# A change to a kernel

A Trainium2 kernel in raw Bass. Each change is traced through the code before it is run; then its result is given, and at the end why.

## The inputs

From the reference program:

~~~python
kernel_name = 'mk_flamingo_gated_d1_seqx_r8_ed53b6'
~~~

The reference program's inputs, by name, type and shape:

~~~text
x: float32 [32, 64, 256]
ctx_2048: float32 [32, 64, 256]
mask_BxS2_bk0: bool [32, 64]
g_xattn: float32 [1]
g_ffn: float32 [1]
L0_ffn_gate_w: float32 [16, 256]
L0_ffn_w1: float32 [16, 352, 256]
L0_ffn_w2: float32 [16, 256, 176]
L0_ffn_shared_w1: float32 [704, 256]
L0_ffn_shared_w2: float32 [256, 352]
~~~

## The kernel

This version passes the check below. Parts that the changes do not touch are left out, as marked.

~~~python
from contextlib import ExitStack
import concourse.bass as bass
from concourse import mybir
B, S, M, D = 32, 64, 64, 256
P = 128
N = B * S
T = N // P
BT = P // S
KC = D // P
G = 4
NGRP = T // G
GT = G * P
E, I, TOPK = 16, 176, 6
IC = 2
IR = I // IC
SI = 352
SC = -(-SI // P)
W1C = KC * 2 * I
ROW = D + E
U = 8
R = 4
ST = (TOPK * N + E * (P - 1)) // P
SW = -(-ST // U) * U
EPS = 1e-5
MASKED = -1e30 * D ** 0.5
# ... lines 26 to 32 stand in the diff
def sparse_block(nc, x, ctx_n, ctx_t, mask, gates, gate_w, w1, w1s, w2, w2s, consts, sel, out):
    f32, f32r, f16 = mybir.dt.float32, mybir.dt.float32r, mybir.dt.float16
    u8, i32, u32 = mybir.dt.uint8, mybir.dt.int32, mybir.dt.uint32
    ALU, ACT, AX = mybir.AluOpType, mybir.ActivationFunctionType, mybir.AxisListType
    rows_dram = nc.dram_tensor("rows_dram", (N + P, ROW), f32, kind="Internal").ap()
    sums = [nc.dram_tensor(f"sum_{k}", (N + P, D), f32, kind="Internal").ap() for k in "xy"]
    with ExitStack() as stack:
        def sem(name):
            return stack.enter_context(nc.semaphore(name))
        def allocator(s):
            return lambda name, shape, dt=f32: s.enter_context(nc.sbuf_tensor(name, shape, dt))
        sb = allocator(stack)
        W1h, W1l = sb("W1h", [P, E, KC, 2 * I], f32r), sb("W1l", [P, E, KC, 2 * I], f32r)
        const = sb("const", [P, C_END])
        gates_in, gate_tanh, half_tanh = sb("gates_in", [P, 2]), sb("gate_tanh", [P, 2]), sb("half_tanh", [P, 1])
        rows = sb("rows", [P, G, ROW])
        xTh, xTl = sb("xTh", [P, KC * GT], f32r), sb("xTl", [P, KC * GT], f32r)
        y = sb("y", [P, G, D])
        chosen = sb("chosen", [P, T, E], f16)
# ... lines 52 to 55 left out
        ones, zeros16 = sb("ones", [P, P], f16), sb("zeros16", [P, (T + 1) * E], f16)
        tiles_of, expert_of = sb("tiles_of", [P, E]), sb("expert_of", [P, 2])
        prefix = sb("prefix", [P, 2, 8 + E])
        wide = sb("wide", [P, 2, T * E])
        base = sb("base", [P, 2, E])
        places = sb("places", [P, T, 8])
        place_bits = sb("place_bits", [P, 3, T * 8], i32)
        tile_no, slot_no = sb("tile_no", [P, T, 8], f16), sb("slot_no", [P, T, 8], f16)
        first = ExitStack()
        sb = allocator(first)
# ... lines 66 to 71 stand in the diff
        Gh, Gl = gate_parts_r[:, :, 0, :], gate_parts_r[:, :, 1, :]
        raw_gate = sb("raw_gate", [P, KC, E])
        mask_words = sb("mask_words", [BT, T, P // 4], i32)
        mask_in = mask_words[:, :, :].bitcast(u8)
        any_valid, selector = sb("any_valid", [BT, T]), sb("selector", [BT, P])
# ... lines 77 to 87 stand in the diff
        act_s = sb("act_s", [P, 2, GT])
        hsh, hsl = sb("hsh", [P, SC, GT], f32r), sb("hsl", [P, SC, GT], f32r)
        zero = sb("zero", [P, ROW])
        first.close()
        HOT_BYTES = 2 * HOT * TOPK * (P + 2 * SW)
        hot = ExitStack()
        sb = allocator(hot)
        hot_slot = sb("hot_slot", [P, HOT, P, TOPK], f16)
        hot_tile01 = sb("hot_tile01", [P, HOT, SW, TOPK], f16)
        hot_tile = sb("hot_tile", [P, HOT, SW, TOPK], f16)
        hot.close()
        later = ExitStack()
        sb = allocator(later)
# ... lines 101 to 108 stand in the diff
        part = sb("part", [P, NGRP, 2, G, D])
        last.close()
        bank = stack.enter_context(nc.psum_tensor("bank", [P, 8, 512], f32))
        xnT_ps = bank[:, 0:2, :].rearrange("p b (t c n) -> p (b t) c n", t=2, c=KC)
        read_ps = bank[:, 0:2, :].rearrange("p b (t n) -> p (b t) n", t=2)
        score_ps = bank[:, 2, :].rearrange("p (t n) -> p t n", t=G)
        x2T_ps = [bank[:, b, :].rearrange("p (t c n) -> p t c n", t=2, c=KC) for b in (7, 3)]
        logit_ps = bank[:, 3, 0:G * 2 * E].rearrange("p (t q e) -> p t q e", t=G, q=2)
        outs_ps = [bank[:, b, :].rearrange("p (t n) -> p t n", t=2) for b in (3, 6)]
        gate_ps, up_ps = [bank[:, 4, :], bank[:, 6, :]], [bank[:, 5, :], bank[:, 7, :]]
        valid_ps = bank[:, 7, 0:T]
        rank_ps = bank[:, 0, 0:(T + 1) * E].rearrange("p (t e) -> p t e", e=E)
        inverse_ps = bank[:, 1, 0:SW]
        expert_ps = bank[0:1, 2, 0:P]
        gT_ps, gu_ps, hT_ps, y_ps = bank[:, 0:2, :], bank[:, 2:4, :], bank[:, 4:6, :], bank[:, 6:8, :]
# ... lines 124 to 136 stand in the diff
        rstd_made = [sem("rstd_made"), sem("rstd2_made")]
        shift_made = sem("shift_made")
        xn_made, xnT_done, xnT_made = sem("xn_made"), sem("xnT_done"), sem("xnT_made")
        scored, max_made, exp_made = sem("scored"), sem("max_made"), sem("exp_made")
        probsT_done, probsT_made, readout_done = sem("probsT_done"), sem("probsT_made"), sem("readout_done")
        x2n_made = sem("x2n_made")
        x2T_done, xTh_made, xTl_made = sem("x2T_done"), sem("xTh_made"), sem("xTl_made")
        logits_done, logits_shifted, route_exp, weights_made = (
            sem("logits_done"), sem("logits_shifted"), sem("route_exp"), sem("weights_made"))
        s_up_done, s_tanh_made, s_act_made, s_high_made, s_low_made, s_last_low_made = (
            sem("s_up_done"), sem("s_tanh_made"), sem("s_act_made"), sem("s_high_made"), sem("s_low_made"),
            sem("s_last_low_made"))
        s_down_done, s_out_made = sem("s_down_done"), sem("s_out_made")
        ranked, places_made = sem("ranked"), sem("places_made")
        hot_made, hot_scaled, hot_used = (
            sem("hot_made"), sem("hot_scaled"), sem("hot_used"))
        ids_made, expert_counted, expert_turned, expert_made = (
            sem("ids_made"), sem("expert_counted"), sem("expert_turned"), sem("expert_made"))
        vector_step, pool_step = sem("vector_step"), sem("pool_step")
        gathered = [sem(f"gathered_{k}") for k in range(R)]
        scattered = [sem(f"scattered_{k}") for k in range(R)]
        c_xT_done, c_xTh_made, c_xTl_made = sem("c_xT_done"), sem("c_xTh_made"), sem("c_xTl_made")
        c_up_done, c_tanh_made, c_gated_made, c_hidden_made = (
            sem("c_up_done"), sem("c_tanh_made"), sem("c_gated_made"), sem("c_hidden_made"))
        c_hT_done, c_hTh_made, c_hTl_made, c_down_done, c_y_made = (
            sem("c_hT_done"), sem("c_hTh_made"), sem("c_hTl_made"), sem("c_down_done"), sem("c_y_made"))
        parts_in = [sem(f"parts_in_{g}") for g in range(NGRP)]
        summed, out_stored = sem("summed"), sem("out_stored")
        block = stack.enter_context(nc.Block())
        identity = const[:, C_IDENT:C_IDENT + P]
        def wait(eng, s, value):
            if not (isinstance(value, int) and value <= 0):
                eng.wait_ge(s, value)
        def groups(eng, body):
            body(0)
            with eng.Fori(1, NGRP - 2) as n:
                body(n)
            body(NGRP - 2, front=False)
# ... lines 175 to 188 left out
        def turn_experts(eng, i, before):
            turns_made[0] += 1
            regs = [eng.alloc_register(f"expert_{turns_made[0]}_{q}") for q in range(before + U)]
            eng.load(regs, tile_expert[0:1, bass.ds(i * U - before, len(regs))])
            return {q - before: bass.RuntimeValue.of_register_unchecked(reg, min_val=0, max_val=E - 1)
                    for q, reg in enumerate(regs)}
        def high2(act, q):
            act.wait_ge(raw2_in[q % RAW2], 16 * (q // RAW2 + 1))
            nc.scalar.copy(W2h[:, 2 * q:2 * q + 2, :, :].rearrange("p e c n -> p (e c n)"),
                           raw2[:, q % RAW2, :, :].rearrange("p e n -> p (e n)")).then_inc(high2_made, 1)
        def low2(eng, engine, q):
            eng.wait_ge(high2_made, q + 1)
            at = slice(2 * q, 2 * q + 2)
            engine.tensor_tensor(W2l[:, at, :, :].rearrange("p e c n -> p (e c n)"),
                                 raw2[:, q % RAW2, :, :].rearrange("p e n -> p (e n)"),
                                 W2h[:, at, :, :].bitcast(f32).rearrange("p e c n -> p (e c n)"),
                                 ALU.subtract).then_inc(low2_made[q in BY_POOL2], 1)
# ... lines 206 to 211 left out
        def _(sp):
            def load_x(g):
                wait(sp, moments_made[0], g)
                wait(sp, x2_stored, (g - 1) * 16)
                wait(sp, x2n_made, g - 1)
                sp.dma_start(x_in[:, g % 2, :, :],
                             x[bass.ds(g * GT, GT), :].rearrange("(t p) d -> p t d", p=P)).then_inc(x_arrived, 16)
            def load_ctx(g):
                wait(sp, moments_made[1], g)
                sp.dma_start(ctxT_in[:, :, :, :], ctx_t[:, bass.ds(g * G, G), :, :]).then_inc(ctx_arrived, 16)
                sp.dma_start(ctx_in[:, :, :], ctx_n[bass.ds(g * GT, GT), :].rearrange("(t p) d -> p t d", p=P)
                             ).then_inc(ctx_arrived, 16)
            def load_piece(k, src, cols, made):
                wait(sp, low_made, made)
                sp.dma_start(raw[:, k, 0:cols], src).then_inc(raw_in[k], 16)
            def store_x2(g):
# ... lines 228 to 241 stand in the diff
                sp.dma_start(dst, src).then_inc(consts_in, 16)
            load_ctx(0)
            load_x(1)
            load_piece(0, w1s[:, 0, :], 2 * SI, 0)
            load_piece(1, w1s[:, 1, :], 2 * SI, 0)
            load_piece(2, w2s[:, :], SC * D, 0)
            for k in range(3):
                load_piece((3 + k) % 4, w1[k, :, :], W1C, k)
            sp.wait_ge(zero_made, 1)
            sp.dma_start(rows_dram[N:N + P, :], zero[:, :]).then_inc(pads_stored, 16)
            for total in sums:
# ... lines 253 to 258 stand in the diff
                    load_x(n + 2)
# ... lines 260 to 283 stand in the diff
                for a in range(2):
                    sp.dma_start(part[:, g, a, :, :],
                                 sums[a][g * GT:(g + 1) * GT, :].rearrange("(t p) d -> p t d", p=P)
                                 ).then_inc(parts_in[g], 16)
            for g in range(NGRP):
                sp.wait_ge(summed, g + 1)
                sp.dma_start(out[g * GT:(g + 1) * GT, :].rearrange("(t p) d -> p t d", p=P),
                             part[:, g, 0, :, :]).then_inc(out_stored, 16)
            sp.wait_ge(out_stored, 16 * NGRP)
        @block.tensor
        def _(pe):
# ... lines 295 to 298 left out
            def transpose_xn(g):
                pe.wait_ge(xn_made, g + 1)
                wait(pe, moments_made[1], g)
                for t in range(G):
                    for c in range(KC):
                        end = nc.tensor.transpose(xnT_ps[:, t, c, :], xn[:, t, c * P:(c + 1) * P], identity)
                end.then_inc(xnT_done, 1)
            def scores(g):
                pe.wait_ge(ctx_arrived, g * 32 + 32)
                pe.wait_ge(xnT_made, g + 1)
                for t in range(G):
                    nc.tensor.matmul(score_ps[:, t, :], selector_r[:, :],
                                     bias[:, bass.ds(g * G + t, 1), :].rearrange("b t m -> b (t m)"),
                                     start=True, stop=False)
                    for c in range(KC):
                        end = nc.tensor.matmul(score_ps[:, t, :], xnT[:, t, c, :], ctxT_in[:, t, c, :],
                                               start=False, stop=c == KC - 1)
                end.then_inc(scored, 1)
            def transpose_probs(g):
                pe.wait_ge(exp_made, g + 1)
                for t in range(G):
                    end = nc.tensor.transpose(score_ps[:, t, :], probs[:, t, :], identity)
                end.then_inc(probsT_done, 1)
            def readout(g):
                pe.wait_ge(probsT_made, g + 1)
                for t in range(G):
                    end = nc.tensor.matmul(read_ps[:, t, :], probsT[:, t, :], ctx_in[:, t, :], start=True, stop=True)
                end.then_inc(readout_done, 1)
            def transpose_x2n(g, h):
                pe.wait_ge(x2n_made, g + 1)
                wait(pe, logits_shifted, g)
                wait(pe, s_act_made, 3 * g - 1)
                for t in range(2):
                    for c in range(KC):
                        end = nc.tensor.transpose(x2T_ps[h][:, t, c, :], rows[:, 2 * h + t, c * P:(c + 1) * P], identity)
                end.then_inc(x2T_done, 1)
            def logits(g):
                pe.wait_ge(xTl_made, 2 * g + 2)
                wait(pe, s_out_made, 2 * g - 1)
# ... lines 338 to 342 left out
            def shared_up(g, c, parts=(0, 1)):
                pe.wait_ge(xTl_made, 2 * g + 2)
                if c == 1:
                    wait(pe, s_out_made, 2 * g)
                wait(pe, s_act_made, 3 * g + c - 1)
# ... lines 348 to 356 left out
            def shared_down(g, h, rows_read):
# ... lines 358 to 369 left out
                end.then_inc(s_down_done, 1)
# ... lines 371 to 381 left out
            def body(n, front=True):
# ... lines 383 to 388 left out
                if front:
# ... lines 390 to 392 left out
                if front:
# ... lines 394 to 402 left out
            n = NGRP - 1
# ... lines 404 to 407 left out
            pe.wait_ge(weights_made, NGRP)
            nc.tensor.matmul(bank[:, 0, 0:(T + 1) * E], ones[:, :], zeros16[:, :], start=True, stop=False)
            nc.tensor.matmul(bank[:, 0, 0:T * E], tri[:, :], chosen[:, :, :].rearrange("p t e -> p (t e)"),
                             start=False, stop=False)
            for t in range(T):
                later_tiles = chosen[:, t:t + 1, :].to_broadcast([P, T - t, E])
                end = nc.tensor.matmul(rank_ps[:, t + 1:T + 1, :], ones[:, :], later_tiles,
                                       start=False, stop=t == T - 1)
            end.then_inc(ranked, 1)
# ... lines 417 to 423 stand in the diff
                end.then_inc(hot_used, 1)
                if t == 1:
                    shared_down(n, 1, 2 * NGRP)
# ... lines 427 to 430 left out
            def step(j, k, i, experts):
                static = isinstance(j, int)
                def transpose_rows(j1, k1, i1):
                    pe.wait_ge(gathered[k1], i1 * 16 + 16)
                    wait(pe, c_xTl_made, j1 - 1)
                    for c in range(KC):
                        end = nc.tensor.transpose(gT_ps[:, k1 % 2, c * P:(c + 1) * P],
                                                  rows[:, k1 % R, c * P:(c + 1) * P], identity)
# ... lines 439 to 443 left out
                if not static or j < ST:
                    e = experts[k]
                    pe.wait_ge(c_xTl_made, j + 1)
                    wait(pe, c_hidden_made, j - 1)
                    for c in range(KC):
                        at = slice((k % 2) * 2 * P + c * P, (k % 2) * 2 * P + (c + 1) * P)
                        end = split_product(gu_ps[:, k % 2, 0:2 * I], xTh[:, at], xTl[:, at],
                                            W1h[:, bass.ds(e, 1), c, :].rearrange("p e n -> p (e n)"),
                                            W1l[:, bass.ds(e, 1), c, :].rearrange("p e n -> p (e n)"),
                                            c == 0, c == KC - 1)
                    end.then_inc(c_up_done, 1)
                if static and j == 1:
                    pe.wait_ge(low2_made[False], E // 2 - len(BY_POOL2))
                    pe.wait_ge(low2_made[True], len(BY_POOL2))
                if (not static) or 1 <= j <= ST:
                    k1 = (k - 1) % R
                    pe.wait_ge(c_hidden_made, j)
                    wait(pe, c_hTl_made, j - 2)
                    for c in range(IC):
                        end = nc.tensor.transpose(hT_ps[0:IR, k1 % 2, c * P:(c + 1) * P],
                                                  hidden[:, k1 % 2, c * IR:(c + 1) * IR], identity)
                    end.then_inc(c_hT_done, 1)
                if (not static) or 2 <= j <= ST + 1:
# ... lines 467 to 469 left out
                    wait(pe, c_y_made, j - 3)
                    for c in range(IC):
                        end = split_product(y_ps[:, k2 % 2, 0:D], hTh[:, k2 % 2, c, :], hTl[:, k2 % 2, c, :],
                                            W2h[:, bass.ds(e, 1), c, :].rearrange("p e n -> p (e n)"),
                                            W2l[:, bass.ds(e, 1), c, :].rearrange("p e n -> p (e n)"),
                                            c == 0, c == IC - 1)
# ... lines 476 to 478 left out
            pe.wait_ge(s_out_made, 2 * NGRP)
            slot_tiles(pe, step, lambda i: turn_experts(pe, i, 0 if isinstance(i, int) and i == 0 else R))
        @block.scalar
        def _(act):
# ... lines 483 to 492 left out
            def exp_scores(g):
                act.wait_ge(max_made, g + 1)
                for t in range(G):
                    end = nc.scalar.activation(probs[:, t, :], score_ps[:, t, :], ACT.Exp, bias=small[:, 1, t:t + 1],
                                               scale=D ** -0.5, accum_out=small[:, 2, t:t + 1])
                end.then_inc(exp_made, 1)
            def copy_probsT(g):
                act.wait_ge(probsT_done, g + 1)
                nc.scalar.copy(probsT[:, :, :].rearrange("p t n -> p (t n)"), bank[:, 2, :]).then_inc(probsT_made, 1)
            def high_x2n(g, h):
                act.wait_ge(x2T_done, 2 * g + h + 1)
                nc.scalar.copy(xTh[:, :].rearrange("p (c t n) -> p t c n", c=KC, t=G)[:, 2 * h:2 * h + 2, :, :],
                               x2T_ps[h]).then_inc(xTh_made, 1)
            def exp_logits(g):
                act.wait_ge(logits_shifted, g + 1)
                nc.scalar.activation(router[:, 0, :, :], router[:, 1, :, :], ACT.Exp).then_inc(route_exp, 1)
            def shared_tanh(g, c):
                act.wait_ge(s_up_done, 3 * g + c + 1)
                if c == 0:
                    wait(act, s_last_low_made, g)
                else:
                    wait(act, s_low_made, 2 * g + c - 1)
# ... lines 515 to 517 left out
            def shared_high(g, c):
                act.wait_ge(s_act_made, 3 * g + c + 1)
                if c == 0:
                    wait(act, s_down_done, 2 * g)
                r = srows(c)
                nc.scalar.copy(hsh[0:r, c, :], act_s[0:r, c % 2, :]).then_inc(s_high_made, 1)
            def shared_out(g, h):
                act.wait_ge(s_down_done, 2 * g + h + 1)
                wait(act, shared_stored[h], g * 16)
# ... lines 527 to 530 left out
            def high_expert(e, k, value):
                high(k, W1h[:, bass.ds(e, 1), :, :].rearrange("p e c n -> p (e c n)"), W1C, value)
# ... lines 533 to 541 left out
            high(2, W2sh[:, :, :].rearrange("p c n -> p (c n)"), SC * D, 16)
            norm_x(1)
            copy_xnT(1)
            high_expert(0, 3, 16)
            def body(n, front=True):
                def expert(k):
                    high_expert(n * 4 + 4 + k, (3 + k) % 4, n * 16 + (32 if k == 0 else 48))
# ... lines 549 to 555 stand in the diff
                shared_tanh(n, 1)
# ... lines 557 to 562 stand in the diff
                high_x2n(n + 1, 1)
                shared_high(n, 2)
                expert(2)
                if front:
# ... lines 567 to 577 left out
            n = NGRP - 1
            shared_tanh(n, 0)
            shared_high(n, 0)
            exp_logits(n)
# ... lines 582 to 584 left out
            def scale_hot(t):
                act.wait_ge(hot_made, t + 1)
                if t >= HOT:
                    act.wait_ge(hot_used, t - HOT + 1)
# ... lines 589 to 606 stand in the diff
                def high_rows(j1, k1):
                    act.wait_ge(c_xT_done, j1 + 1)
                    nc.scalar.copy(xTh[:, (k1 % 2) * 2 * P:(k1 % 2 + 1) * 2 * P], gT_ps[:, k1 % 2, 0:2 * P]
# ... lines 610 to 618 left out
                if (not static) or 1 <= j <= ST:
                    act.wait_ge(c_hT_done, j)
                    nc.scalar.copy(hTh[:, (k - 1) % 2, :, :], hT_ps[0:IR, (k - 1) % 2, 0:IC * P].rearrange(
                        "p (c n) -> p c n", c=IC)).then_inc(c_hTh_made, 1)
                if (not static) or 2 <= j <= ST + 1:
                    k2 = (k - 2) % R
                    act.wait_ge(c_down_done, j - 1)
                    wait(act, scattered[k2], (i * (U // R) + (k - 2) // R) * 16)
                    nc.scalar.copy(y[:, k2, :], y_ps[:, k2 % 2, 0:D]).then_inc(c_y_made, 1)
            act.wait_ge(shared_stored[0], 16 * NGRP)
            act.wait_ge(shared_stored[1], 16 * NGRP)
            slot_tiles(act, step)
        @block.vector
        def _(dve):
            def chained(ins, value):
                ins.then_inc(vector_step, 1)
                dve.wait_ge(vector_step, value)
            def chain_over():
                dve.sem_clear(vector_step)
            def x_tile(g, t):
                return x_in[:, bass.ds(g % 2, 1), t, :].rearrange("p g d -> p (g d)")
            def moments_of(k, g):
                first = 2 if k else 1
                for t in range(G):
                    end = nc.vector.bn_stats(stats[:, k, t, :],
                                             x_tile(g, t))
                chained(end, first)
                for t in range(G):
                    end = nc.vector.bn_aggr(moments[:, k, t, :], stats[:, k, t, :])
                end.then_inc(moments_made[k], 1)
                chain_over()
            def rstd_here(g, k):
                n = newton[:, k, :, :]
                dve.wait_ge(moments_made[k], g + 1)
                chained(nc.vector.tensor_scalar(n[:, 0, :], moments[:, k, :, 1], EPS, None, ALU.add), 1)
                nc.vector.tensor_scalar(n[:, 1, :], n[:, 0, :], -0.5, None, ALU.mult)
                chained(nc.vector.tensor_scalar(n[:, 2, :].bitcast(i32), n[:, 0, :].bitcast(i32), -0.5,
                                                float(0x5f3759df), ALU.mult, ALU.add), 2)
                for q, (src, dst) in enumerate(((2, 5), (5, 6), (6, 7))):
                    chained(nc.vector.tensor_tensor(n[:, 3, :], n[:, src, :], n[:, src, :], ALU.mult), 3 + 3 * q)
                    chained(nc.vector.tensor_tensor(n[:, 4, :], n[:, 3, :], n[:, 1, :], ALU.mult), 4 + 3 * q)
# ... lines 660 to 665 left out
            def norm(g, k, dst):
                dve.wait_ge(rstd_made[k], g + 1)
                for t in range(G):
                    end = nc.vector.tensor_scalar(dst[:, t, 0:D],
                                                  x_tile(g, t),
                                                  moments[:, k, t, 0:1], newton[:, k, 7, t:t + 1],
                                                  ALU.subtract, ALU.mult)
                return end
            def norm_x(g):
                norm(g, 0, xn).then_inc(xn_made, 1)
            def score_max(g):
                dve.wait_ge(scored, g + 1)
                chained(nc.vector.tensor_reduce(out=small[:, 0, :], in_=score_ps, axis=AX.X, op=ALU.max), 1)
                nc.vector.tensor_scalar(small[:, 1, :], small[:, 0, :], -(D ** -0.5), None, ALU.mult
                                        ).then_inc(max_made, 1)
                chain_over()
            def attend(g):
                dve.wait_ge(exp_made, g + 1)
                chained(nc.vector.reciprocal(small[:, 3, :], small[:, 2, :]), 1)
                chained(nc.vector.tensor_tensor(small[:, 4, :], small[:, 3, :], valid_gate[:, bass.ds(g * G, G)],
                                                ALU.mult), 2)
                chain_over()
                dve.wait_ge(readout_done, g + 1)
                for t in range(G):
                    xt = x_tile(g, t)
                    end = nc.vector.scalar_tensor_tensor(out=xt, in0=read_ps[:, t, :], scalar=small[:, 4, t:t + 1],
                                                         in1=xt, op0=ALU.mult, op1=ALU.add)
                chained(end, 1)
            def norm_x2(g):
                wait(dve, rows_stored, g * 16)
                norm(g, 1, rows).then_inc(x2n_made, 1)
            def low_x2n(g, h):
                dve.wait_ge(xTh_made, 2 * g + h + 1)
                view = [a.rearrange("p (c t n) -> p t c n", c=KC, t=G)[:, 2 * h:2 * h + 2, :, :]
# ... lines 700 to 704 left out
            def route(g):
                dve.wait_ge(logits_done, g + 1)
                chained(nc.vector.tensor_copy(router[:, 0, :, :], logit_ps[:, :, 1, :]), 1)
                chained(nc.vector.tensor_tensor(router[:, 2, :, :], logit_ps[:, :, 0, :], router[:, 0, :, :], ALU.add), 2)
                chained(nc.vector.tensor_reduce(out=rsmall[:, 0, :], in_=router[:, 2, :, :], axis=AX.X, op=ALU.max), 3)
                nc.vector.tensor_tensor(router[:, 1, :, :], router[:, 2, :, :],
                                        rsmall[:, 0, :].unsqueeze(2).to_broadcast([P, G, E]), ALU.subtract
                                        ).then_inc(logits_shifted, 1)
                dve.wait_ge(route_exp, g + 1)
                chained(nc.vector.tensor_reduce(out=rsmall[:, 1, :], in_=router[:, 0, :, :], axis=AX.X, op=ALU.add), 4)
                chained(nc.vector.reciprocal(rsmall[:, 2, :], rsmall[:, 1, :]), 5)
                chained(nc.vector.tensor_tensor(router[:, 1, :, :], router[:, 0, :, :],
                                                rsmall[:, 2, :].unsqueeze(2).to_broadcast([P, G, E]), ALU.mult), 6)
                for t in range(G):
                    end = nc.vector.max(out=top8[:, t, :], in_=router[:, 1, t, :])
                chained(end, 7)
                chained(nc.vector.memset(top8[:, :, TOPK:8], -1.0), 8)
                for t in range(G):
                    end = nc.vector.match_replace(out=router[:, 2, t, :], in_to_replace=top8[:, t, :],
                                                  in_values=router[:, 1, t, :], imm_value=-1.0)
# ... lines 725 to 730 stand in the diff
            def shared_act(g, c):
                r = srows(c)
                a = act_s[0:r, c % 2, :]
                dve.wait_ge(s_tanh_made, 3 * g + c + 1)
                chained(nc.vector.scalar_tensor_tensor(out=a, in0=a, scalar=1.0, in1=gate_ps[c % 2][0:r, :],
                                                       op0=ALU.add, op1=ALU.mult), 1)
                nc.vector.scalar_tensor_tensor(out=a, in0=a, scalar=half_tanh[0:r, :], in1=up_ps[c % 2][0:r, :],
                                               op0=ALU.mult, op1=ALU.mult).then_inc(s_act_made, 1)
                chain_over()
            def one_hots(t):
                if t >= HOT:
                    dve.wait_ge(hot_used, t - HOT + 1)
                for of, number, width in ((hot_slot, slot_no, P), (hot_tile01, tile_no, SW)):
# ... lines 744 to 749 stand in the diff
            dve.wait_ge(x_arrived, 16)
            moments_of(0, 0)
            rstd_here(0, 0)
            norm_x(0)
            def make_bias(tiles):
                nc.vector.tensor_scalar(bias[:, tiles, :], mask_in[:, tiles, :], 1.0, -MASKED, ALU.subtract, ALU.mult
# ... lines 756 to 763 left out
            moments_of(0, 1)
            score_max(0)
            dve.wait_ge(gates_made, 1)
            nc.vector.tensor_scalar(half_tanh[:, :], gate_tanh[:, 1:2], 0.5, None, ALU.mult)
            dve.wait_ge(valid_spread, 1)
            nc.vector.tensor_scalar(valid_gate[:, :], valid_ps, gate_tanh[:, 0:1], None, ALU.mult
                                    ).then_inc(valid_made, 1)
            nc.vector.memset(zero[:, :], 0.0).then_inc(zero_made, 1)
            make_bias(slice(G, T))
            nc.vector.tensor_copy(iotas[:, :, :],
                                  const[:, C_IOTA:C_IOTA + P].unsqueeze(2).to_broadcast([P, P, TOPK]))
            nc.vector.tensor_copy(tri[:, :], const[:, C_TRI:C_TRI + P])
# ... lines 776 to 779 left out
            moments_of(1, 0)
            rstd_here(0, 1)
            norm_x2(0)
# ... lines 783 to 797 stand in the diff
                shared_low(dve, nc.vector, n, 2)
                if front:
                    score_max(n + 2)
# ... lines 801 to 804 left out
            n = NGRP - 1
            shared_act(n, 0)
            route(n)
            shared_act(n, 1)
            dve.wait_ge(ranked, 1)
            over = wide[:, 0, :].rearrange("p (e k) -> p e k", e=E)
            chained(nc.vector.tensor_tensor(over, rank_ps[:, T, :].unsqueeze(2).to_broadcast([P, E, T]),
                                            const[:, C_K128:C_K128 + T].unsqueeze(1).to_broadcast([P, E, T]),
# ... lines 813 to 815 left out
            for q in range(4):
                d = 1 << q
                chained(nc.vector.tensor_tensor(prefix[:, (q + 1) % 2, 8:], prefix[:, q % 2, 8:],
                                                prefix[:, q % 2, 8 - d:8 + E - d], ALU.add), 4 + q)
            chained(nc.vector.tensor_tensor(base[:, 0, :], prefix[:, 0, 8:], tiles_of[:, :], ALU.subtract), 8)
            chained(nc.vector.tensor_scalar(base[:, 1, :], base[:, 0, :], float(P), 1.0, ALU.mult, ALU.add), 9)
            w0, w1_ = (wide[:, q, :].rearrange("p (t e) -> p t e", e=E) for q in range(2))
            chained(nc.vector.tensor_tensor(w0, rank_ps[:, 0:T, :],
                                            base[:, 1, :].unsqueeze(1).to_broadcast([P, T, E]), ALU.add), 10)
            chained(nc.vector.tensor_tensor(w1_, w0, chosen[:, :, :], ALU.mult), 11)
            for t in range(T):
# ... lines 827 to 836 left out
            chain_over()
            shared_act(n, 2)
            shared_low(dve, nc.vector, n, 2)
            dve.wait_ge(places_made, 1)
# ... lines 841 to 848 stand in the diff
                    chained(nc.vector.tensor_reduce(out=expert_of[:, 0:1], in_=prefix[:, 1, 8:], axis=AX.X,
                                                    op=ALU.add), 2)
                    nc.vector.tensor_scalar(expert_of[:, 1:2], expert_of[:, 0:1], float(E - 1), None, ALU.min
                                            ).then_inc(expert_counted, 1)
                    chain_over()
            dve.wait_ge(hot_used, T)
            chained(nc.vector.tensor_scalar(wide[:, 0, 0:SW], inverse_ps, 0.0, const[:, C_PAD:C_PAD + 1],
                                            ALU.is_equal, ALU.mult), 1)
            nc.vector.scalar_tensor_tensor(out=slot_ids[:, :], in0=inverse_ps, scalar=-1.0, in1=wide[:, 0, 0:SW],
                                           op0=ALU.add, op1=ALU.add).then_inc(ids_made, 1)
            chain_over()
# ... lines 860 to 866 stand in the diff
                static = isinstance(j, int)
                def low_rows(j1, k1):
                    dve.wait_ge(c_xTh_made, j1 + 1)
# ... lines 870 to 876 left out
                if not static or j < ST:
# ... lines 878 to 880 left out
                    nc.vector.scalar_tensor_tensor(out=g, in0=g, scalar=1.0, in1=gu_ps[:, k % 2, 0:I],
                                                   op0=ALU.add, op1=ALU.mult).then_inc(c_gated_made, 1)
                    dve.wait_ge(c_gated_made, j + 1)
                    nc.vector.scalar_tensor_tensor(out=hidden[:, k % 2, :], in0=g, scalar=rows[:, k % R, bass.ds(e + D, 1)],
                                                   in1=gu_ps[:, k % 2, I:2 * I], op0=ALU.mult, op1=ALU.mult
# ... lines 886 to 888 left out
                if (not static) or 2 <= j <= ST + 1:
                    wait(dve, scattered[(k - 2) % R], (i * (U // R) + (k - 2) // R) * 16)
                if (not static) or 1 <= j <= ST:
                    k1 = (k - 1) % 2
                    dve.wait_ge(c_hTh_made, j)
                    nc.vector.tensor_tensor(hTl[:, k1, :, :], hT_ps[0:IR, k1, 0:IC * P].rearrange("p (c n) -> p c n", c=IC),
# ... lines 895 to 899 left out
            for g in range(NGRP):
# ... lines 901 to 904 left out
        def _(pool):
            def rstd(g):
                n = newton[:, 0, :, :]
                step = [0]
                def chained(ins):
                    step[0] += 1
                    ins.then_inc(pool_step, 1)
                    pool.wait_ge(pool_step, step[0])
                pool.wait_ge(moments_made[0], g + 1)
                chained(nc.gpsimd.tensor_tensor(n[:, 0, :], moments[:, 0, :, 1], eps[:, :], ALU.add))
                nc.gpsimd.tensor_scalar(n[:, 1, :], n[:, 0, :], -0.5, None, ALU.mult)
                chained(nc.gpsimd.tensor_scalar(n[:, 2, :].bitcast(i32), n[:, 0, :].bitcast(i32), -0.5,
                                                float(0x5f3759df), ALU.mult, ALU.add))
                for src, dst in ((2, 5), (5, 6), (6, 7)):
                    chained(nc.gpsimd.tensor_tensor(n[:, 3, :], n[:, src, :], n[:, src, :], ALU.mult))
                    chained(nc.gpsimd.tensor_tensor(n[:, 4, :], n[:, 3, :], n[:, 1, :], ALU.mult))
# ... lines 921 to 924 left out
                nc.gpsimd.tensor_scalar(shift[:, :], n[:, 3, :], -1.0, None, ALU.mult).then_inc(shift_made, 1)
# ... lines 926 to 929 left out
            def low_expert(e, k, value):
                low(W1l[:, bass.ds(e, 1), :, :].rearrange("p e c n -> p (e c n)"), k,
                    W1h[:, bass.ds(e, 1), :, :].bitcast(f32).rearrange("p e c n -> p (e c n)"), W1C, value)
# ... lines 933 to 938 left out
            low(W2sl[:, :, :].rearrange("p c n -> p (c n)"), 2, W2sh[:, :, :].bitcast(f32).rearrange("p c n -> p (c n)"),
                SC * D, 3)
            for k in range(4):
                low_expert(k, (3 + k) % 4, 4 + k)
            def body(n, front=True):
                def expert(k):
                    low_expert(n * 4 + 4 + k, (3 + k) % 4, n * 4 + 8 + k)
                if front:
# ... lines 947 to 954 left out
            for c in range(2):
                shared_low(pool, nc.gpsimd, NGRP - 1, c)
            for q in BY_POOL2:
                low2(pool, nc.gpsimd, q)
            def no_wait_in_dma():
                pool.sem_inc(dma_allowed, 1)
            def gather(j, k):
                pool.wait_ge(gather_ids_made, j + 1)
                no_wait_in_dma()
                nc.gpsimd.indirect_dma_start(
                    out=rows[:, k, :], out_offset=None, in_=rows_dram,
                    in_offset=bass.IndirectOffsetOnAxis(ap=gather_ids[:, k:k + 1], axis=0),
                    bounds_check=N + P - 1).then_inc(gathered[k], 16)
            def step(j, k, i, experts):
# ... lines 969 to 972 left out
                if not static or j + AHEAD < ST:
                    wait(pool, c_hidden_made, j)
                    gather(j + AHEAD, (k + AHEAD) % R)
                if not static or j >= 3:
                    k3 = (k - 3) % R
                    wait(pool, scattered[(k - 5) % R], (i * (U // R) + (k - 5) // R + 1) * 16)
# ... lines 979 to 981 left out
                    nc.gpsimd.indirect_dma_start(
                        out=sums[k3 % 2], out_offset=bass.IndirectOffsetOnAxis(ap=scatter_ids[:, k3:k3 + 1], axis=0),
                        in_=y[:, k3, :], in_offset=None, bounds_check=N + P - 1,
                        compute_op=ALU.add).then_inc(scattered[k3], 16)
# ... lines 986 to 991 stand in the diff
            slot_tiles(pool, step)
def kernel(x, ctx_2048, mask_BxS2_bk0, g_xattn, g_ffn, L0_ffn_gate_w, L0_ffn_w1, L0_ffn_w2,
           L0_ffn_shared_w1, L0_ffn_shared_w2):
# ... lines 995 to 998 left out
    x, ctx = np.asarray(x).reshape(N, D), np.asarray(ctx_2048).reshape(N, D)
    ctx_t = c(ctx.reshape(T, P, KC, P).transpose(3, 0, 2, 1))
    mask = np.zeros((BT, T, P), np.uint8)
    bits = np.asarray(mask_BxS2_bk0).view(np.uint8).reshape(T, BT, M)
# ... lines 1003 to 1006 left out
    gate_w = c(np.asarray(L0_ffn_gate_w).T.reshape(KC, P, E).transpose(1, 0, 2))
    w1 = c(np.asarray(L0_ffn_w1).reshape(E, 2 * I, KC, P).transpose(0, 3, 2, 1).reshape(E, P, W1C))
    w1s = c(np.asarray(L0_ffn_shared_w1).reshape(2 * SI, KC, P).transpose(2, 1, 0))
    w2 = c(np.asarray(L0_ffn_w2).reshape(E, D, IC, IR).transpose(3, 0, 2, 1).reshape(IR, E, IC * D))
    w2s = np.concatenate([np.asarray(L0_ffn_shared_w2).T, np.zeros((SC * P - SI, D), f)])
    w2s = c(w2s.reshape(SC, P, D).transpose(1, 0, 2).reshape(P, SC * D))
# ... lines 1013 to 1017 left out
    consts[:, C_K128:C_K128 + T] = P * np.arange(T)[None, :]
    consts[:, C_ID1:C_ID1 + T] = P * np.arange(T)[None, :] + n[:, None] + 1
    consts[:, C_PAD] = N + 1 + n
    sel = c(np.repeat(np.eye(BT, dtype=f), S, axis=1))
    arrays = {"x": x, "ctx_n": ctx, "ctx_t": ctx_t, "mask": mask, "gates": gates, "gate_w": gate_w,
              "w1": w1, "w1s": w1s, "w2": w2, "w2s": w2s, "consts": consts, "sel": sel}
# ... lines 1024 to 1026 left out
    out = nc.dram_tensor("out", (N, D), mybir.dt.float32, kind="ExternalOutput").ap()
    sparse_block(nc, out=out, **args)
    r = run_bass_kernel_spmd(nc, [{"in_" + k: c(a) for k, a in arrays.items()}], core_ids=[0])
    return r.results[0]["out"].reshape(B, S, D)
~~~

## The check

Each version is built for the chip and then run in the instruction-level simulator with its race detector on. The run must end, and the outputs must be finite and agree with the reference within bounds. A version can fail by a data race, a semaphore race, a deadlock, NaN or inf, wrong values, a read of memory that it has not written, or a refusal by the build. The simulator fills memory that was never written with NaN and refuses most reads of bytes that still belong to an earlier tile. The race detector takes semaphore waits and drains, with what follows from them, as order. Queue order serves between TensorE's matmuls and transposes, except in the row-tile case below; on another engine it does not order a compute instruction's write after an earlier compute instruction's read, whatever the distance. It also counts as data races, when nothing orders them, two engines on one PSUM bank and 32-partition quadrant, reads included; two matmuls from different row tiles of one tiling mode into one bank and quadrant; and two Pool instructions in which different Q7 cores both read or both write the same 16 partitions, the cores being counted from each operand's start partition. A wait on an engine's compute instruction covers its earlier compute instructions. Most reads of SBUF or PSUM bytes last written under another tensor's name are refused, padding included.

## Change 1, to the kernel above

~~~diff
--- before.py
+++ after.py
@@ -26,7 +26,7 @@
 AHEAD = 3
 C_IDENT, C_IOTA, C_TRI, C_K128, C_ID1, C_PAD, C_END = 0, 128, 256, 384, 400, 416, 417
 RAW2 = 3
-BY_POOL2 = (1, 3, 5)
+BY_POOL2 = (0, 1, 2, 3)
 HOT = 4
 def srows(c):
     return min(P, SI - c * P)
@@ -66,6 +66,8 @@
         RAWC = max(W1C, SC * D)
         raw = sb("raw", [P, 4, RAWC])
         ctx_in, ctxT_in = sb("ctx_in", [P, G, D]), sb("ctxT_in", [P, G, KC, P])
+        xn, xnT = sb("xn", [P, G, D]), sb("xnT", [P, G, KC, P])
+        probs, probsT = sb("probs", [P, G, P]), sb("probsT", [P, G, P])
         W1sh, W1sl = sb("W1sh", [P, KC, 2 * SI], f32r), sb("W1sl", [P, KC, 2 * SI], f32r)
         W2sh, W2sl = sb("W2sh", [P, SC, D], f32r), sb("W2sl", [P, SC, D], f32r)
         gate_parts_r = sb("gate_parts_r", [P, KC, 2, E], f32r)
@@ -77,11 +79,9 @@
         bias, selector_r = sb("bias", [BT, T, P], f32r), sb("selector_r", [BT, P], f32r)
         valid_gate = sb("valid_gate", [P, T])
         x_in = sb("x_in", [P, 2, G, D])
-        xn, xnT = sb("xn", [P, G, D]), sb("xnT", [P, G, KC, P])
         stats, moments = sb("stats", [P, 2, G, 6]), sb("moments", [P, 2, G, 2])
         newton, eps, shift = sb("newton", [P, 2, 8, G]), sb("eps", [P, G]), sb("shift", [P, G])
         small = sb("small", [P, 8, G])
-        probs, probsT = sb("probs", [P, G, P]), sb("probsT", [P, G, P])
         router = sb("router", [P, 3, G, E])
         rsmall = sb("rsmall", [P, 4, G])
         top8 = sb("top8", [P, G, 8])
@@ -101,8 +101,8 @@
         gated, hidden = sb("gated", [P, 2, I]), sb("hidden", [P, 2, I])
         hTh, hTl = sb("hTh", [IR, 2, IC, P], f32r), sb("hTl", [IR, 2, IC, P], f32r)
         sb("hot_rest", [P, HOT_BYTES // 4 - 4 * I - 4 * IC * P])
+        raw2 = sb("raw2", [IR, RAW2, 2, IC * D])
         W2h, W2l = sb("W2h", [IR, E, IC, D], f32r), sb("W2l", [IR, E, IC, D], f32r)
-        raw2 = sb("raw2", [IR, RAW2, 2, IC * D])
         later.close()
         last = ExitStack()
         sb = allocator(last)
@@ -124,13 +124,15 @@
         consts_in, x_arrived, ctx_arrived = sem("consts_in"), sem("x_arrived"), sem("ctx_arrived")
         raw_in = [sem(f"raw_in_{k}") for k in range(4)]
         raw2_in = [sem(f"raw2_in_{k}") for k in range(RAW2)]
-        x2_stored, rows_stored, pads_stored = sem("x2_stored"), sem("rows_stored"), sem("pads_stored")
+        x2_stored, rows_stored, weights_stored, pads_stored = (
+            sem("x2_stored"), sem("rows_stored"), sem("weights_stored"), sem("pads_stored"))
         shared_stored = [sem("shared_stored_0"), sem("shared_stored_1")]
         gates_made, valid_reduced, valid_spread, valid_made, bias_made, routing_consts, zero_made, gate_parts = (
             sem("gates_made"), sem("valid_reduced"), sem("valid_spread"), sem("valid_made"), sem("bias_made"),
             sem("routing_consts"), sem("zero_made"), sem("gate_parts"))
         high_made, low_made = sem("high_made"), sem("low_made")
         gather_ids_made, scatter_ids_made = sem("gather_ids_made"), sem("scatter_ids_made")
+        x_seen = sem("x_seen")
         dma_allowed = sem("dma_allowed")
         high2_made, low2_made = sem("high2_made"), [sem("low2_by_vector"), sem("low2_by_pool")]
         moments_made = [sem("moments_made"), sem("moments2_made")]
@@ -228,14 +230,26 @@
                 sp.wait_ge(moments_made[1], g + 1)
                 sp.dma_start(sums[0][bass.ds(g * GT, GT), :].rearrange("(t p) d -> p t d", p=P),
                              x_in[:, g % 2, :, :]).then_inc(x2_stored, 16)
-            def store_rows(g):
+            def store_x2n(g):
+                sp.wait_ge(x2n_made, g + 1)
+                sp.dma_start(rows_dram[bass.ds(g * GT, GT), 0:D].rearrange("(t p) d -> p t d", p=P),
+                             rows[:, :, 0:D]).then_inc(rows_stored, 16)
+            def store_weights(g):
                 sp.wait_ge(weights_made, g + 1)
-                sp.dma_start(rows_dram[bass.ds(g * GT, GT), :].rearrange("(t p) d -> p t d", p=P),
-                             rows[:, :, :]).then_inc(rows_stored, 16)
+                sp.dma_start(rows_dram[bass.ds(g * GT, GT), D:ROW].rearrange("(t p) d -> p t d", p=P),
+                             rows[:, :, D:ROW]).then_inc(weights_stored, 16)
             def store_shared(g, h):
                 sp.wait_ge(s_out_made, 2 * g + h + 1)
                 sp.dma_start(sums[1][bass.ds(g * GT + h * 2 * P, 2 * P), :].rearrange("(t p) d -> p t d", p=P),
                              y[:, 2 * h:2 * h + 2, :]).then_inc(shared_stored[h], 16)
+            def second_weights(pieces):
+                sp.wait_ge(moments_made[1], NGRP)
+                for q in pieces:
+                    if q >= RAW2:
+                        before = q - RAW2
+                        pool = before in BY_POOL2
+                        sp.wait_ge(low2_made[pool], sum((p in BY_POOL2) == pool for p in range(before + 1)))
+                    sp.dma_start(raw2[:, q % RAW2, :, :], w2[:, 2 * q:2 * q + 2, :]).then_inc(raw2_in[q % RAW2], 16)
             load_x(0)
             for dst, src in ((const[:, :], consts), (mask_words[:, :, :], mask), (selector[:, :], sel),
                              (gates_in[:, :], gates), (raw_gate[:, :, :], gate_w)):
@@ -253,6 +267,7 @@
                 sp.dma_start(total[N:N + P, :], zero[:, 0:D]).then_inc(pads_stored, 16)
             load_ctx(1)
             store_x2(0)
+            store_x2n(0)
             load_piece(2, w1[3, :, :], W1C, 3)
             def body(n):
                 if n + 2 < NGRP:
@@ -260,24 +275,20 @@
                 for k in range(4):
                     sp.wait_ge(low_made, n * 4 + 4 + k)
                     sp.dma_start(raw[:, (3 + k) % 4, 0:W1C], w1[n * 4 + 4 + k, :, :]).then_inc(raw_in[(3 + k) % 4], 16)
-                store_rows(n)
                 store_x2(n + 1)
                 if n + 2 < NGRP:
                     load_ctx(n + 2)
+                store_x2n(n + 1)
+                store_weights(n)
                 store_shared(n, 0)
                 store_shared(n, 1)
             for n in range(NGRP - 1):
                 body(n)
-            store_rows(3)
+            second_weights(range(RAW2))
+            store_weights(NGRP - 1)
             store_shared(3, 0)
             store_shared(3, 1)
-            sp.wait_ge(s_down_done, 2 * NGRP)
-            for q in range(E // 2):
-                if q >= RAW2:
-                    before = q - RAW2
-                    pool = before in BY_POOL2
-                    sp.wait_ge(low2_made[pool], sum((p in BY_POOL2) == pool for p in range(before + 1)))
-                sp.dma_start(raw2[:, q % RAW2, :, :], w2[:, 2 * q:2 * q + 2, :]).then_inc(raw2_in[q % RAW2], 16)
+            second_weights(range(RAW2, E // 2))
             for k in range(R):
                 sp.wait_ge(scattered[k], 16 * len(range(k, ST, R)))
             for g in range(NGRP):
@@ -417,7 +428,10 @@
             shared_up(n, 2)
             shared_down(n, 0, 2 * NGRP)
             for t in range(T):
-                pe.wait_ge(hot_scaled, t + 1)
+                if t % 2:
+                    pe.wait_ge(hot_made, t + 1)
+                else:
+                    pe.wait_ge(hot_scaled, t // 2 + 1)
                 for r in range(TOPK):
                     end = nc.tensor.matmul(inverse_ps, hot_slot[:, t % HOT, :, r], hot_tile[:, t % HOT, :, r],
                                            start=t == 0 and r == 0, stop=t == T - 1 and r == TOPK - 1)
@@ -549,7 +563,6 @@
                 shared_tanh(n, 0)
                 copy_probsT(n + 1)
                 shared_high(n, 0)
-                exp_logits(n)
                 expert(0)
                 if front:
                     norm_x(n + 2)
@@ -557,6 +570,7 @@
                 expert(1)
                 shared_tanh(n, 2)
                 shared_high(n, 1)
+                exp_logits(n)
                 if front:
                     copy_xnT(n + 2)
                 high_x2n(n + 1, 0)
@@ -589,18 +603,16 @@
                 nc.scalar.activation(hot_tile[:, t % HOT, :, :], hot_tile01[:, t % HOT, :, :], ACT.Copy,
                                      scale=const[:, C_ID1 + t:C_ID1 + t + 1]).then_inc(hot_scaled, 1)
             scale_hot(0)
-            scale_hot(1)
             shared_out(n, 0)
             scale_hot(2)
             shared_out(n, 1)
-            for t in range(3, T):
+            for t in range(4, T, 2):
                 scale_hot(t)
                 if t == 6:
                     act.wait_ge(expert_turned, 1)
                     nc.scalar.copy(tile_expert[:, :], expert_ps[:, 0:SW]).then_inc(expert_made, 1)
-                if t >= 6 and t % 2 == 0:
-                    high2(act, t // 2 - 3)
-            for q in range(T // 2 - 3, E // 2):
+                high2(act, t // 2 - 2)
+            for q in range(T // 2 - 2, E // 2):
                 high2(act, q)
             def step(j, k, i, experts):
                 static = isinstance(j, int)
@@ -725,6 +737,7 @@
                 chained(end, 9)
                 now = chosen[:, bass.ds(g * G, G), :]
                 chained(nc.vector.tensor_scalar(now, router[:, 2, :, :], 0.0, None, ALU.is_lt), 10)
+                wait(dve, weights_stored, g * 16)
                 nc.vector.scalar_tensor_tensor(out=rows[:, :, D:ROW], in0=router[:, 1, :, :], scalar=half_tanh[:, :],
                                                in1=now, op0=ALU.mult, op1=ALU.mult).then_inc(weights_made, 1)
                 chain_over()
@@ -744,6 +757,11 @@
                     end = nc.vector.tensor_tensor(of[:, t % HOT, :, :], iotas[:, 0:width, :],
                                                   number[:, t, 0:TOPK].unsqueeze(1).to_broadcast([P, width, TOPK]),
                                                   ALU.is_equal)
+                if t % 2:
+                    chained(end, 1)
+                    end = nc.vector.tensor_scalar(hot_tile[:, t % HOT, :, :], hot_tile01[:, t % HOT, :, :],
+                                                  const[:, C_ID1 + t:C_ID1 + t + 1], None, ALU.mult)
+                    chain_over()
                 end.then_inc(hot_made, 1)
             def ids(ring, j1, k1, made):
                 nc.vector.tensor_copy(ring[:, k1:k1 + 1], slot_ids[:, bass.ds(j1, 1)]).then_inc(made, 1)
@@ -783,15 +801,15 @@
             def body(n, front=True):
                 if front:
                     dve.wait_ge(x_arrived, n * 16 + 48)
+                    dve.sem_inc(x_seen, 1)
+                    moments_of(0, n + 2)
                 shared_act(n, 0)
-                if front:
-                    moments_of(0, n + 2)
-                route(n)
                 attend(n + 1)
                 moments_of(1, n + 1)
                 rstd_here(n + 1, 1)
                 norm_x2(n + 1)
                 shared_act(n, 1)
+                route(n)
                 shared_act(n, 2)
                 low_x2n(n + 1, 0)
                 low_x2n(n + 1, 1)
@@ -841,8 +859,6 @@
             dve.wait_ge(low_made, 3 + E)
             for t in range(T):
                 one_hots(t)
-                if t in (9, 13):
-                    low2(dve, nc.vector, (t - 9) // 2)
                 if t == 1:
                     chained(nc.vector.tensor_scalar(prefix[:, 1, 8:], prefix[:, 0, 8:], const[:, C_ID1:C_ID1 + 1],
                                                     None, ALU.is_lt), 1)
@@ -860,7 +876,7 @@
             dve.wait_ge(ids_made, 1)
             for q in range(AHEAD + 1):
                 ids(gather_ids, q, q, gather_ids_made)
-            for q in (4, 6, 7):
+            for q in range(len(BY_POOL2), E // 2):
                 low2(dve, nc.vector, q)
             dve.wait_ge(expert_made, 1)
             def step(j, k, i, experts):
@@ -986,6 +1002,7 @@
             pool.wait_ge(ids_made, 1)
             pool.wait_ge(pads_stored, 16 * 3)
             pool.wait_ge(rows_stored, 16 * NGRP)
+            pool.wait_ge(weights_stored, 16 * NGRP)
             pool.wait_ge(x2_stored, 16 * NGRP)
             for h in range(2):
                 pool.wait_ge(shared_stored[h], 16 * NGRP)
~~~

### Trace

1. The diff, hunk by hunk:
- `BY_POOL2` becomes (0,1,2,3).
- `xn, xnT, probs, probsT` move ahead of `W1sh`; `raw2` moves ahead of `W2h`.
- New semaphores `weights_stored` and `x_seen`.
- `store_rows` splits into `store_x2n` (columns 0:D) and `store_weights` (D:ROW). `second_weights` waits on `moments_made[1]` instead of `s_down_done`.
- PE waits `hot_made` for odd t and `hot_scaled` t//2+1 for even t.
- ACT: `exp_logits(n)` comes later; `scale_hot` runs for even t only; `high2` starts at t=4.
- DVE: `route` waits on `weights_stored`; `one_hots` scales odd t; `moments_of(0, n+2)` comes earlier and `route(n)` later; all four DVE `low2` run after the ids.
- Pool waits on `weights_stored`.

2. Layout, offsets from the start of `first`. `raw` 0..12288, `ctx_in` ..16384, `ctxT_in` ..20480, `xn` ..24576, `xnT` ..28672, `probs` ..30720, `probsT` ..32768, then `W1sh`. ST=111 and SW=112, so HOT_BYTES=16896. `raw2` holds 12288 B at 16896..29184, `W2h` spans 29184..61952 and `W2l` 61952..94720. Neither region changes its total.

3. Does the early `raw2` load hit live data? It covers `ctxT_in`, `xn`, `xnT` and 512 B of `probs`. SP waits `moments_made[1]` for 4. That increment follows `attend(3)`, which waits `readout_done` 4. The readout follows `probsT_made`, `probsT_done`, `exp_made` and the scores of group 3. All writers and readers of the four buffers are behind it, so the old wait on the shared expert is not needed for these bytes.

4. `W2h` covers `probsT`, the shared weights, `bias` and `valid_gate`. `high2(0)` at t=4 follows `shared_out(n, 1)`, whose wait is `s_down_done` 2*3+1+1 = 8. PE had also waited `weights_made` 4 by then. Last readers on PE and DVE are covered.

5. `W2l` q=0 and 1 lie on `x_in`, q=2 on stats to `act_s`, and q=3 on `act_s` and `hsh`. Pool now writes q=0 and q=2. `low2` waits `high2_made`, which carries step 4's chain; DVE's `route(3)` and Pool's own `shared_low` reads lie behind `s_down_done` 8. The DMA reads of `x_in` by `store_x2` are a separate question. `x_in` and `W2l` both shift by 12288, so the overlay is as before. The raw2 loads that feed `high2` are still issued after `store_x2(3)` on SP, and ACT still waits on shared stores issued after it. The Trainium skill (DMA) says completion is not FIFO per issuing engine, so this stays a small residual; the printed lines weaken nothing here.

6. `raw2` slots: q=3 waits pool count 1, q=4 count 2, q=5 count 3, q=6 count 4, and q=7 (before=4) waits the vector count 1. PE later waits 4 and 4. Can this circle? `high2(7)` needs DVE `low2(4)`, which follows `hot_used` 16; that needs `scale_hot(14)`, issued before `high2(5)`. `low2(4)` needs `high2(4)` at t=12. SP reaches q=3 after `s_out_made` 8, produced before t=4. No circle.

7. Hot tiles. t=0: ACT increments `hot_scaled` to 1. t=1: DVE chains on the one-hot, scales it and increments `hot_made` to 2, the value PE waits for. t=2: `hot_scaled` 2. t=14: 8; t=15: `hot_made` 16. For reuse at t=5, DVE waits `hot_used` 2; that PE group had waited `hot_made` 2, so DVE's earlier read of `hot_tile01` is covered. Even slots are covered through ACT. The `vector_step` chain starts at 1 and is cleared, so the t==1 block starts from zero. The first odd `hot_tile` writes fall on `ctx_in` and `ctxT_in`, whose readers ended by `readout_done` 4. An fp16 tile with an fp32 [P,1] scalar is legal on VectorE; products reach 2048 and are exact in fp16.

8. Rows. `norm_x2(n+1)` now precedes `route(n)` and so loses its `logits_done` wait. Does PE still read group n from `rows`? `shared_act(n,0)` waits `s_tanh_made` 3n+1, which comes from `shared_up(n,0)`, after `xTl_made` 2n+2 and hence after both transposes. The DMA read is covered by `rows_stored` (n+1)*16. Weights occupy other columns; `route(g)` waits `weights_stored` g*16 (0 is skipped, then 16, 32, 48). Gathers wait 64 on both semaphores. Each store waits for a DVE step that already saw the previous count, so only one is in flight per semaphore.

9. `moments_of(0, n+2)` now precedes `shared_act(n,0)`. Could Pool still read `moments`, or ACT still read `newton` and `shift`, of group n+1? DVE has already done `score_max(n+1)`, whose `scored` wait follows `xnT_made`, `xn_made` and Pool's rstd. For n=0, `score_max(1)` must precede `body(0)`, because `attend(1)` there needs exp of scores 1 and the body makes only `score_max(n+2)`. That also orders reuse of `stats`.

10. Deadlock between ACT and DVE. DVE in `route(n)` waits `route_exp`; ACT first does `shared_tanh(n,2)` and `shared_high(n,1)`. These need `shared_up(n,2)`, Pool's low part 0 and `s_act_made` 3n+2, the last given by `shared_act(n,1)`, before `route`. Could PE stand before `shared_up(n,2)` on `logits_shifted`? That increment is issued before the `route_exp` wait. The left-out PE order cannot put there anything needing DVE work after `shared_act(n,2)`, since `shared_act(n,2)` itself needs `shared_up(n,2)` and came before that work in the passing order too. The last group keeps its order.

11. SP order: `store_x2n(0)` precedes body(0), and `store_x2n(n+1)` is issued before `store_weights(n)`, so `norm_x2(n+2)` finds its store issued. DVE's wait on `x_arrived` keeps its place at the head of the body.

12. PSUM bank 3: logits of n are read by `route(n)` later. The x2n transpose into bank 3 waits `logits_shifted` n+1, incremented after both logit reads. Logits(n+1) follows that transpose. `shared_down` has left-out lines, but its h=0 output shares bank 3 with that transposed block; the final one follows `weights_made` 4. `router` reuse is covered by `shared_act(n,2)`'s chained wait.

13. `x_seen` is only incremented, so no wait can be satisfied wrongly. It and `weights_stored` leave the semaphore count under the 256 on the core, of which some are reserved.

14. Weighing: no certain fault was found. The riskiest new access is the early DMA into `raw2` over `ctxT_in`, `xn`, `xnT` and `probs`, closed by `sp.wait_ge(moments_made[1], NGRP)`. The next riskiest is `norm_x2(n+1)` before `route(n)`, closed by the wait in `shared_act(n, 0)`. Left-out PE lines leave a modest doubt; the forecast is a pass.

Verdict before the run: it passes the check (chance of passing: 83 in 100).

### Result

The version passed the check.

## Why change 1 passed

A near version deadlocked:

~~~text
DeadlockException: Deadlock detected!
simulate(): machine quiescent with 20 timeline(s) still parked — deadlock:
  core 0 I-103: parked on SemWait { wait: SyncWait { sync_type: semaphore, id: 154, ant_name: Some("weights_made"), wait_mode: sem_ge_imm, wait_value: Some(1), wait_reg: None }, receive_overhead_ns: 0 }
  core 0 I-2338: parked on SemWait { wait: SyncWait { sync_type: semaphore, id: 152, ant_name: Some("logits_shifted"), wait_mode: sem_ge_imm, wait_value: Some(1), wait_reg: None }, receive_overhead_ns: 8 }
[cut]
~~~

From that version to this one:

~~~diff
--- before.py
+++ after.py
@@ -564,5 +564,4 @@
                 copy_probsT(n + 1)
                 shared_high(n, 0)
-                exp_logits(n)
                 expert(0)
                 if front:
@@ -572,4 +571,5 @@
                 shared_tanh(n, 2)
                 shared_high(n, 1)
+                exp_logits(n)
                 if front:
                     copy_xnT(n + 2)
~~~

The easiest place to break was the ACT/DVE exchange once `route(n)` moved behind `shared_act(n, 1)` on the Vector engine. That call waits `s_tanh_made` 3n+2, the increment of `shared_tanh(n, 1)`.

The near version kept `exp_logits(n)` ahead of `expert(0)` and `shared_tanh(n, 1)`. Its first instruction waits `logits_shifted` n+1, which only `route(n)` gives. ACT therefore waited for route, and route stood behind a DVE wait for an ACT instruction not yet reached.

For n=0 the message fits. I-2338 is parked on `logits_shifted` at 1, likely `exp_logits(0)`. I-103 is parked on `weights_made` at 1, likely SP's `store_weights(0)`, a consequence. The DVE entry is not among the printed ones.

Here `exp_logits(n)` follows `shared_high(n, 1)`, whose wait `s_act_made` 3n+2 comes from `shared_act(n, 1)`. `shared_tanh(n, 1)` and `shared_tanh(n, 2)` are already issued, so DVE reaches `route(n)`. The printed `shared_up` wait for c=2, `s_act_made` 3n+1, needs only `shared_act(n, 0)`.

The rule comes from the code: each engine runs its stream in order, so two engines' streams must not each hold, behind its own wait, the very increment that the other's wait needs.

The trace in hindsight. The forecast was right. Step 10 decided it: it tested ACT against DVE at the new place of `exp_logits` and listed `shared_up(n,2)`, Pool's low part 0 and `s_act_made` 3n+2 as what ACT needs first, the last of them given before `route`. It did not say that the old place would close a circle.

Recounted: HOT_BYTES 16896, `raw2` 16896..29184, `W2l` from 61952 with `x_in` on the same start, waits 8, 16 and 64.

Step 9 (that `score_max(1)` precedes the body), step 10 (PE order) and step 12 (`shared_down`) rest on left-out lines; the pass settles these doubts for the simulator. Step 5's residual on the `x_in` stores is settled there too, but not for the chip.

To carry over. When a call that two engines exchange semaphores over is moved on one engine, walk both streams in order for the first trip and check that the partner's wait does not stand ahead of an instruction the moved call now needs.
